# A change to a kernel

A Trainium2 kernel in raw Bass. Each change is traced through the code before it is run; then its result is given, and at the end why.

## The inputs

From the reference program:

~~~python
kernel_name = 'mk_cond_seq_d2_seqx_r4_d7c5d6'
~~~

The reference program's inputs, by name, type and shape:

~~~text
x: float32 [64, 64, 512]
itok_B_17_1546: int32 [64]
itok_B_1_2: int32 [64]
_lenS: int32 [64]
L0_cond_Wq: float32 [512, 512]
L0_cond_Wk: float32 [512, 512]
L0_cond_Wv: float32 [512, 512]
L0_cond_Wp: float32 [512, 512]
L0_cond_bp: float32 [512]
L0_cond_cW1: float32 [512, 2048]
L0_cond_cb1: float32 [2048]
L0_cond_cW2: float32 [2048, 512]
L0_cond_cb2: float32 [512]
L0_cond_mW1: float32 [1024, 2048]
L0_cond_mb1: float32 [2048]
L0_cond_mW2: float32 [2048, 512]
L0_cond_mb2: float32 [512]
L1_cond_W_down: float32 [3, 512, 256]
L1_cond_b_down: float32 [3, 256]
L1_cond_W_up: float32 [3, 256, 512]
L1_cond_b_up: float32 [3, 512]
L1_cond_gamma: float32 [3, 512]
L1_cond_beta: float32 [3, 512]
~~~

## The kernel

This version passes the check below. Parts that the changes do not touch are left out, as marked.

~~~python
from contextlib import ExitStack
import concourse.bass as bass
from concourse import mybir
P = 128
F32 = mybir.dt.float32
F32R = mybir.dt.float32r
I32 = mybir.dt.int32
ALU = mybir.AluOpType
ACT = mybir.ActivationFunctionType
AX_X = mybir.AxisListType.X
B, S, D = 64, 64, 512
H = 4 * D
R, KD = 3, 256
TOK = 512
NT = B * S // TOK
BT = TOK // S
DC = D // P
JH = H // P
NP = TOK // P
SCALE = float(D) ** -0.5
# ... lines 21 to 24 left out
P1, P5, P7, P6, P2, P4, P3 = range(7)
FORM = (0, 2, 4, 5, 1, 3, 6)
BANK = (0, 3, 2, 1, 0, 2, 3)
RHS = ({P1: (0, 1), P2: (2, 3), P3: (6, 7), P5: (8, 9), P7: (10, 11), P6: (12, 13), P4: (4, 5)},
       {P1: (0, 2), P2: (1, 3), P3: (4, 8), P5: (5, 9), P7: (6, 10), P6: (7, 11), P4: (12, 13)})
# ... lines 30 to 49 left out
PRE_W = (1, 1, 1, 1, 1, 1, 1, 0)
def pre_block(Q, place):
    s, r = divmod(Q, 2 * NQ)
    q = r - NQ
    pre = PRE_X if s + 1 < NS else PRE_W
    if q < 0 or place < 3 - pre[q]:
        return None
    return 2 * DC * s + sum(pre[:q]) + place - (3 - pre[q])
LATE = B - 2 * BT
NG = 2 * R
NPAIR = B // 2 + R // 2
NSLOT = 2 * NPAIR
SLOTS_KNOWN = 8 + (2 * NG + 3) + NG + 11
UNROLL = 4
CB1, MB1, BP, CB2, MB2 = 0, JH, 2 * JH, 2 * JH + DC, 2 * JH + 2 * DC
NBIAS = 2 * JH + 3 * DC
def program(nc, xT, xk, w1c, w1m, w2c, w2m, wqT, wkT, wvT, wp, bias, target, role,
            wd, wu, bd, bu, gamma, beta, out):
    wa_dram = nc.dram_tensor("wa_blocks", (2 * DC, P, D), F32).ap()
    z_dram = nc.dram_tensor("z_by_batch", (B, P, DC * S), F32).ap()
    cf_dram = nc.dram_tensor("cms", (NT, P, DC, TOK), F32).ap()
    wu_dram = nc.dram_tensor("wu_halves", (2, P, R * (KD // P) * D), F32).ap()
    bd_dram = nc.dram_tensor("bd_halves", (2, R * KD), F32).ap()
    x_dram = nc.dram_tensor("x_halves", (NT, 2, P, DC, TOK), F32).ap()
    ctx = ExitStack()
    with ctx:
        def sb(name, shape, dt=F32, on=ctx):
            return on.enter_context(nc.sbuf_tensor(name, shape, dt))
        def sem(name):
            return ctx.enter_context(nc.semaphore(name))
        def f32(ap):
            return ap.bitcast(F32)
        def hl(name, shape, on=ctx):
            return sb(name + "_hi", shape, F32R, on), sb(name + "_lo", shape, F32R, on)
        bias_sb = sb("bias_sb", [P, NBIAS])
        ident = sb("ident", [P, P])
        iota_p = sb("iota_p", [P, DC])
        iota_f = sb("iota_f", [P, NSLOT])
        ohb = sb("ohb", [P, DC, B])
        first_t = sb("first_t", [1, NPAIR], I32)
        second_t = sb("second_t", [1, NPAIR], I32)
        role_t = sb("role_t", [1, NPAIR], I32)
        bucol = sb("bucol", [P, R, DC])
        mhalf = sb("mhalf", [P, 1])
# ... lines 94 to 99 stand in the diff
        rinv = sb("rinv", [P, 1])
        pe_ = sb("p_exp", [P, P])
        pn = sb("p_norm", [P, P])
        tgt_i = sb("tgt_i", [P, B], I32)
        tgt_f = sb("tgt_f", [P, B])
        with ExitStack() as l1_rows:
            gam = sb("gam", [P, R, D], on=l1_rows)
            bet = sb("bet", [P, R, D], on=l1_rows)
            yo = sb("yo", [P, UNROLL, D], on=l1_rows)
            yg = sb("yg", [P, 2, D], on=l1_rows)
        w1_hi, w1_lo = hl("w1", [P, RING, D])
        wr = sb("w1_blocks", [P, 7, D])
        wd_st = wr[:, 0:6, :].rearrange("p (r h) n -> p r (h n)", h=2)
        w2_st = sb("w2_st", [P, 2, D])
        with ExitStack() as at_pre:
            pt_hl = sb("pt_hi_lo", [P, 2, P], F32R, at_pre)
            s_sb = sb("s_sb", [P, S], on=at_pre)
        pre_x = sb("pre_x", [P, TOK])
        pre_hi = sb("pre_hi", [P, TOK], F32R)
        with ExitStack() as sorting:
            role_i = sb("role_i", [B, 1], I32, sorting)
# ... lines 121 to 124 left out
            before = sb("before", [B, B], on=sorting)
# ... lines 126 to 137 left out
            slots = sb("slots", [1, 3, NPAIR, 2], on=sorting)
            empty = sb("empty", [1, NPAIR, 2], on=sorting)
            fill = sb("fill", [1, 3, NPAIR], on=sorting)
            pick = sb("pick", [1, 3, NPAIR], on=sorting)
# ... lines 142 to 158 left out
        f1 = sb("f1", [P, DC, TOK])
# ... lines 160 to 164 left out
        with ExitStack() as at_af:
            zr = sb("z_rest", [P, DC, TOK], on=at_af)
            zc = sb("z_cms", [P, DC, TOK], on=at_af)
            with ExitStack() as at_l1:
                wd_hi, wd_lo = hl("wd", [P, R, DC, KD], at_l1)
                zs = sb("zs", [P, 4, 2, DC, S], on=at_l1)
# ... lines 171 to 232 left out
        pt_mm, pt_hi_s, pt_lo_s = sem("pt_mm"), sem("pt_hi_ready"), sem("pt_lo_ready")
        o_mm, o_part, o_sum, o_hi, o_lo = sem("output_mm"), sem("output_part"), sem("output_summed"), sem("output_hi"), sem("output_lo")
        x2_in, zr_in, zc_in, zc2_in = sem("x_t2_for_sum"), sem("x_t1_for_z"), sem("c_t1_for_z"), sem("c_t2_for_z")
        rest_s, z1_s, z1_ready, z2_s, z2_ready = sem("z1_rest"), sem("z1_unclipped"), sem("z1_ready"), sem("z2_unclipped"), sem("z2_ready")
        z1_stored, z2_stored, last_stored = sem("z1_stored"), sem("z2_stored"), [sem("last_z1_stored"), sem("last_z2_stored")]
        const_in, const_s, pool_c = sem("constants_loaded"), sem("dve_constants"), sem("pool_constants")
        ohb_s, zero_p = sem("onehot_bias"), sem("p_exp_zeroed")
        qk_loaded = [sem(f"wq_wk_loaded{k}") for k in range(DC)]
        wv_loaded, wp_loaded = sem("wv_loaded"), sem("wp_loaded")
        qw_hi, qw_lo = sem("projection_hi"), sem("projection_lo")
        wa_mm, wa_out, wa_stored = sem("product_mm"), sem("product_out"), [sem("qk_stored"), sem("vp_stored")]
        sort_in, sort_v, sort_mm, sorted_s = sem("roles_loaded"), sem("sort_vector"), sem("sort_mm"), sem("order_ready")
        wd_loaded, wd_hi_s, wd_lo_s = sem("down_loaded"), sem("down_hi"), sem("down_lo")
        wu_in = sem("up_halves_in")
        brow_zero, row_in, bu_loaded = sem("bias_rows_zeroed"), sem("bias_rows_in"), sem("up_bias_loaded")
        gb_loaded, ones_s, mhalf_s = sem("gamma_beta_loaded"), sem("ones_ready"), sem("minus_half")
        zl = [sem(f"z_loaded{k}") for k in range(4)]
        zh_s, zl_s, zf_s = sem("z_hi_split"), sem("z_lo_split"), sem("z_plus_bias")
# ... lines 251 to 257 stand in the diff
            return bias_sb[:, col:col + 1]
        def slot_free(w):
            s, r = divmod(w - RING, QW)
            if r < DC:
                return proj_mm, 4 * DC * s + DC + r + 1
            if r < 2 * DC:
                return proj_mm, 4 * DC * (s + 1)
            if r < 2 * DC + NP_A:
                return plain_s, NP_A * s + (C12 if r < 2 * DC + 2 else C22) + 1
            q, k = divmod(r - 2 * DC - NP_A, 7)
            return prod[k], (2 * NQ - 1) * s + q + 1
        def width(g):
            return slice(0, D if g % 2 else D // 2)
        def raw_done(Q):
            s, r = divmod(Q, 2 * NQ)
            return 16 * (6 * NQ * s + (2 * (r + 1) if r < NQ else 2 * NQ + 4 * (r - NQ + 1)))
        block = ctx.enter_context(nc.Block())
        @block.sync
# ... lines 276 to 282 stand in the diff
            sp.dma_start(x_st2[:], xT[1]).then_inc(x_loaded, 16)
            sp.dma_start(role_i[:], role).then_inc(sort_in, 16)
            sp.dma_start(bias_sb[:], bias).then_inc(const_in, 16)
            with nc.allow_non_contiguous_dma("a table of 12 columns, once"):
                for r in range(R):
                    sp.dma_start(bucol[:, r, :], bu[0, r].rearrange("(c p) -> p c", p=P)).then_inc(bu_loaded, 16)
            sp.dma_start(tgt_i[:], target.to_broadcast([P, B])).then_inc(const_in, 16)
            sp.wait_ge(wa_out, DC)
            sp.dma_start(wa_dram[0:DC].rearrange("j p n -> p j n"), wr[:, 0:DC, :]).then_inc(wa_stored[0], 16)
            sp.wait_ge(wa_out, 2 * DC)
            sp.dma_start(wa_dram[DC:2 * DC].rearrange("j p n -> p j n"), h1_tile[:]).then_inc(wa_stored[1], 16)
            def load_wa(s, i):
                k = i % 6
                sp.dma_start(wr[:, k, :], wa_dram[i]).then_inc(wa_in[k], 16)
            def load_blocks(Q):
                q = Q % NQ
                for side in range(2):
                    rows = slice(2 * side, 2 * side + 2)
                    if Q % (2 * NQ) < NQ:
# ... lines 302 to 314 left out
            for s in range(NS):
# ... lines 316 to 327 left out
                for r in range(2 * NQ):
# ... lines 329 to 335 left out
                    elif r == 2 * NQ - 2 and s + 1 < NS:
# ... lines 337 to 339 left out
                    elif r == 2 * NQ - 2:
                        sp.dma_start(wd_st, wd.rearrange("p r k n -> p r (k n)")).then_inc(wd_loaded, 16)
                    if r == NQ - 1:
                        for i, c in enumerate(OB):
                            sp.wait_ge(c1_s, DC * s + i + 1)
                            sp.dma_start(cf_dram[2 * s, :, c, :], f1[:, c, :]).then_inc(c1_stored[c], 16)
                        for i, c in enumerate(OB):
                            sp.wait_ge(part_s, 4 * Q + i + 1)
                            sp.dma_start(cf_dram[2 * s + 1, :, c, :], f2[:, c, :]).then_inc(c2_stored[c], 16)
            def store_z(t, tile, stored):
                sp.dma_start(z_dram[t * BT:(t + 1) * BT].rearrange("b p f -> p b f"),
                            tile[:].rearrange("p c n -> p (c n)").rearrange("p (b f) -> p b f", b=BT)
                            ).then_inc(stored, 16)
            def batch_of(table, n):
                return sp.value_load(table[0:1, n:n + 1], min_val=0, max_val=B - 1)
            def load_z(n, slot):
                batches_ = [batch_of(table, n) for table in (first_t, second_t)]
                if n >= 4:
                    sp.wait_ge(zl_s, n - 3)
                    sp.wait_ge(zf_s, n - 3)
                for k, b in enumerate(batches_):
                    sp.dma_start(zs[:, slot, k, :, :].rearrange("p c s -> p (c s)"),
                                 z_dram[bass.ds(b, 1)].rearrange("o p f -> (o p) f")).then_inc(zl[slot], 16)
# ... lines 363 to 372 stand in the diff
            sp.wait_ge(z2_stored, (NS - 1) * 16)
            sp.wait_ge(prod[P3], (2 * NQ - 1) * NS)
            sp.wait_ge(pre_stored, 32 * (2 * DC * (NS - 1) + 2 * R + 1))
            load_z(0, 0)
            sp.wait_ge(brow_zero, 1)
            sp.dma_start(f32(brow[0:2]).rearrange("p r n -> p (r n)"), bd_dram).then_inc(row_in, 16)
            load_z(1, 1)
            for n in range(2, 4):
# ... lines 381 to 386 stand in the diff
                load_z(n + 4, n)
            def unit(m, u, load):
                if load:
                    load_z(m + 6, (u + 2) % 4)
                if m:
                    store_second(m - 1, u + UNROLL - 1)
            for m in range(NPAIR):
                if m == 4 * UNROLL + 1:
                    sp.wait_ge(last_stored[0], 16)
                    sp.wait_ge(last_stored[1], 16)
                unit(m, m, m + 6 < NPAIR)
                if m == 4:
                    sp.wait_ge(z1_ready, DC * NS)
                    store_z(NT - 2, h2_tile, last_stored[0])
# ... lines 401 to 409 stand in the diff
            nc.gpsimd.memset(before[:], 1.0).then_inc(pool_c, 1)
            nc.gpsimd.memset(mhalf[:], -0.5).then_inc(mhalf_s, 1)
            pool.wait_ge(pool_c, 2)
            pool.wait_ge(mhalf_s, 1)
            nc.gpsimd.affine_select(out=ident[:], in_=ident[:], compare_op=ALU.not_equal, fill=1.0,
                                    base=0, pattern=[[-1, P]], channel_multiplier=1).then_inc(pool_c, 1)
            nc.gpsimd.affine_select(out=before[:], in_=before[:], compare_op=ALU.is_gt, fill=0.0,
                                    base=0, pattern=[[1, B]], channel_multiplier=-1).then_inc(pool_c, 1)
            nc.gpsimd.iota(iota_p[:], pattern=[[P, DC]], base=0, channel_multiplier=1,
                           allow_small_or_imprecise_dtypes=True).then_inc(pool_c, 1)
            nc.gpsimd.iota(iota_f[:], pattern=[[1, NSLOT]], base=0, channel_multiplier=0,
                           allow_small_or_imprecise_dtypes=True).then_inc(pool_c, 1)
            nc.gpsimd.iota(even[:], pattern=[[2, B // 2]], base=0, channel_multiplier=0,
                           allow_small_or_imprecise_dtypes=True).then_inc(pool_c, 1)
            def load_x_halves(t):
                pool.dma_start(f32(xs[t % 2][:]), x_dram[t].rearrange("h p c n -> p h c n")).then_inc(x_in[t % 2], 16)
            def pass_block(b, src, hi, lo):
                if b:
# ... lines 428 to 452 left out
            for s in range(NS):
# ... lines 454 to 478 left out
                else:
                    pool.wait_ge(prod[P3], last)
                    nc.gpsimd.memset(f32(brow[:]), 0.0).then_inc(brow_zero, 1)
                pool.wait_ge(rest_s, DC * (s + 1))
                pool.dma_start(zc[:], cf_dram[2 * s + 1]).then_inc(zc2_in, 16)
                if s + 1 < NS:
                    pool.wait_ge(z1_ready, DC * (s + 1))
                    store_z(2 * s, h2_tile, z1_stored)
            def inverse_std(n, slot):
                pool.wait_ge(ve_s, n + 1)
                nc.gpsimd.tensor_tensor(rstd[:, slot:slot + 1], veps[:, slot:slot + 1], mhalf[:],
                                        ALU.pow).then_inc(rstd_s, 1)
            def store_first(n, u):
                b = pool.value_load(first_t[0:1, bass.ds(n, 1)], min_val=0, max_val=B - 1)
                dst = out[bass.ds(b, 1)].rearrange("o s d -> (o s) d")
                pool.wait_ge(yo_s, n + 1)
                pool.dma_start(dst, yo[0:S, u % UNROLL, :]).then_inc(a_stored[u % UNROLL], 16)
            inverse_std(0, 0)
# ... lines 497 to 504 stand in the diff
                    return k, pair.index(i)
        def place(k, h):
            buf, c = {P1: (f1, h), P2: (f1, h + 2), P3: (f2, h + 2), P5: (f1, h), P7: (f2, h), P6: (f2, h + 2),
                      P4: (f1, h + 2)}[k]
            return buf[:, c, :]
        def differences(i):
            return sum(table(1, n)[0] in (P5, P7, P6, P4) for n in range(i + 1))
        def hidden_src(Q, which):
            if which == C11:
                return GB[Q // NQ % 2][0][:]
            return {C21: f1[:, 1, :], C22: f1[:, 0, :], C12: pc[:, Q % 2, :]}[which]
        def hidden_dst(which):
            tile, j = {C11: (h1_hi, 0), C21: (h1_hi, 1), C12: (h2_hi, 0), C22: (h2_hi, 1)}[which]
            lo = h1_lo if tile is h1_hi else h2_lo
            return tile[:, j, :], lo[:, j, :]
        def half_f32(gi):
            if gi % (8 * NQ) < 4 or gi % (4 * NQ) == 0:
                return pc[:, 1 - gi % 2, :]
# ... lines 523 to 528 stand in the diff
                nc.scalar.copy(wk_hl[:, 0, k, :], f1[:, k, :]).then_inc(qw_hi, 1)
            act.wait_ge(wv_loaded, 16)
            act.wait_ge(wp_loaded, 16)
            act.wait_ge(qw_lo, 2 * DC)
            for k in range(DC):
                nc.scalar.copy(wv_hl[:, 0, k, :], h1_tile[:, k, :]).then_inc(qw_hi, 1)
                nc.scalar.copy(wp_hi[:, k, :], h2_tile[:, k, :]).then_inc(qw_hi, 1)
            def split_x(t):
                act.wait_ge(*((x_loaded, 16 * t) if t else (x0_loaded, 16)))
                for c in range(DC):
                    nc.scalar.copy(xs[t][:, 0, c, :], x_sts[t][:, c, :]).then_inc(x_hi_s, 1)
            def ring_hi(w, src, cols):
                if w >= RING:
                    act.wait_ge(*slot_free(w))
                nc.scalar.copy(w1_hi[:, w % RING, cols], src).then_inc(w1_hi_s, 1)
            def split_a(s, i):
                if s == 0:
                    act.wait_ge(wa_out, DC if i < DC else 2 * DC)
                    src = wr[:, i, :] if i < DC else h1_tile[:, i - DC, :]
# ... lines 548 to 555 left out
            def split_q(Q, k):
                cols = width(Q // NQ)
                if k in (0, 4, 5):
                    act.wait_ge(raw_in, raw_done(Q))
                else:
                    act.wait_ge(sums_s, 4 * (nth(Q) - 1) + {1: 2, 2: 1, 3: 3, 6: 4}[k])
                ring_hi(ring_q(Q, k), wr[:, FORM[k], cols], cols)
            def split_next(Q, k):
                s, r = divmod(Q, 2 * NQ)
                if r < 2 * NQ - 1:
                    split_q(Q + 1, k)
                elif s + 1 < NS:
                    split_a(s + 1, k)
            def split_w2(Q, j):
# ... lines 570 to 572 left out
                elif Q:
# ... lines 574 to 601 left out
            def gelu_plain(s, which):
# ... lines 603 to 608 left out
                elif s:
                    act.wait_ge(hlo_s, 4 * Q)
                gelu_of(Q, which, PLAIN[which][:])
            def form(g, i):
# ... lines 613 to 616 left out
                elif k == P3:
# ... lines 618 to 627 left out
            def quad(Q):
                q = Q % NQ
                if Q % (2 * NQ) == 1:
                    copy_p1(Q)
                    split_q(Q, P3)
                    gelu(Q, C11)
                elif q:
# ... lines 635 to 638 left out
                    split_q(Q, P3)
# ... lines 640 to 658 left out
            def softmax(m):
# ... lines 660 to 662 left out
                for k in range(2):
                    r = slice(k * S, (k + 1) * S)
# ... lines 665 to 685 left out
            def output(m):
# ... lines 687 to 692 left out
                for h in range(2):
                    act.wait_ge(o_mm, 2 * m + h + 1)
                    for c in range(2):
                        ins = nc.scalar.activation((f1, f2)[p // NP][:, 2 * h + c, cols], o_parts(o_bank(h))[:, c, 0],
                                                   ACT.Identity, bias=bcol(BP + 2 * h + c))
                    ins.then_inc(o_part, 1)
            def output_hi(m):
# ... lines 700 to 705 left out
                nc.scalar.copy(a_form[:, DC * t:DC * (t + 1), 0, cols], (f1, f2)[t][:, :, cols]).then_inc(o_hi, 1)
            def attention(s):
# ... lines 708 to 753 left out
                split_q(Q + 1, 0)
                form_a(s, 2)
                form_a(s, 3)
                split_q(Q + 1, 1)
                gelu_plain(s, C22)
                form_a(s, 4)
                form_a(s, 5)
                split_q(Q + 1, 2)
                split_q(Q + 1, 3)
                gelu_plain(s, C12)
                split_q(Q + 1, 4)
                split_q(Q + 1, 5)
                form_a(s, 6)
                form_a(s, 7)
            def stage_c(s):
                for q in range(1, NQ):
                    quad(2 * NQ * s + q)
                Q = 2 * NQ * s + NQ
                tail(Q - 1)
                for i in range(9):
                    form(2 * s + 1, i)
# ... lines 775 to 783 stand in the diff
                tail(2 * NQ * s + 2 * NQ - 1)
            def split_z(n, u):
                if n < 2:
                    act.wait_ge(bu_loaded, 16 * R)
                    act.wait_ge(sorted_s, 3)
                slot = u % 4
                act.wait_ge(zl[slot], (n - slot) * 8 + 32)
                src = zs[:, slot].rearrange("p k c s -> p c k s")
                nc.scalar.copy(z_hi[:, u % 2].rearrange("p c (k s) -> p c k s", k=2), src).then_inc(zh_s, 1)
                r = act.value_load(role_t[0:1, bass.ds(n, 1)], min_val=0, max_val=R - 1)
                for c in range(DC):
                    ins = nc.scalar.activation(zf[:, slot, c, :].rearrange("p (k s) -> p k s", k=2), src[:, c],
                                               ACT.Identity, bias=bucol[:, bass.ds(r, 1), c])
                ins.then_inc(zf_s, 1)
            split_x(0)
            for j in (1, 3):
                act.wait_ge(wa_mm, j + 1)
                nc.scalar.copy(wr[:, 0:DC, j * P:(j + 1) * P],
# ... lines 802 to 815 left out
            act.wait_ge(prod[P3], (2 * NQ - 1) * NS)
            act.wait_ge(wd_loaded, 16)
            for j in range(R):
                nc.scalar.copy(wd_hi[:, j].rearrange("p k n -> p (k n)"), wd_st[:, j, :]).then_inc(wd_hi_s, 1)
            split_z(0, 0)
            split_z(1, 1)
            def gelu_pair(n, slot):
                act.wait_ge(d_mm, n + 1)
                nc.scalar.activation(hs[:, slot, :], d_ps[slot][:, 0:KD], ACT.Gelu).then_inc(hgelu_s, 1)
            def unit(n, u, z, d):
                act.wait_ge(ht_mm, n + 1)
                nc.scalar.copy(ht_hi[:, u % 2, :], ht_ps[u % 2][:, 0:KD]).then_inc(ht_hi_s, 1)
                if z:
                    split_z(n + 2, u + 2)
                if d:
                    gelu_pair(n + 1, (u + 1) % 2)
            gelu_pair(0, 0)
            for n in range(2):
# ... lines 834 to 844 stand in the diff
            nc.vector.memset(ones[:], 1.0).then_inc(const_s, 1)
            dve.wait_ge(pool_c, 7)
            def split_projection(n, lo, hi, src):
                dve.wait_ge(qw_hi, n + 1)
                nc.vector.tensor_tensor(lo, src, f32(hi), ALU.subtract).then_inc(qw_lo, 1)
            nc.vector.memset(ones2f[:], 1.0).then_inc(ones_s, 1)
            dve.wait_ge(ones_s, 1)
            nc.vector.tensor_copy(ones2[:], ones2f[:]).then_inc(ones_s, 1)
            for k in range(DC):
                split_projection(2 * k, t1[:, 1, k, :], t1[:, 0, k, :], f2[:, k, :])
                split_projection(2 * k + 1, wk_hl[:, 1, k, :], wk_hl[:, 0, k, :], f1[:, k, :])
            for k in range(DC):
                split_projection(2 * DC + 2 * k, wv_hl[:, 1, k, :], wv_hl[:, 0, k, :], h1_tile[:, k, :])
                split_projection(2 * DC + 2 * k + 1, wp_lo[:, k, :], wp_hi[:, k, :], h2_tile[:, k, :])
            def onehot_bias():
                dve.wait_ge(const_in, 32)
                nc.vector.tensor_copy(tgt_f[:], tgt_i[:]).then_inc(const_s, 1)
                dve.wait_ge(const_s, 2)
                for c in range(DC):
                    nc.vector.tensor_scalar(ohb[:, c, :], tgt_f[:], iota_p[:, c:c + 1], bcol(CB2 + c),
                                            ALU.is_equal, ALU.add).then_inc(ohb_s, 1)
# ... lines 866 to 870 left out
            def sort_groups():
                dve.wait_ge(sort_in, 16)
                link(nc.vector.tensor_copy(role_f[:], role_i[:]))
                link(nc.vector.tensor_scalar(role_f[:], role_f[:], 0.0, float(R - 1), ALU.max, ALU.min))
                link(nc.vector.tensor_copy(batch_f[:, 0:1], iota_p[0:B, 0:1]))
                link(nc.vector.memset(batch_f[:, 1:2], 1.0))
                link(nc.vector.tensor_copy(batch_f[:, 2:3], role_f[:]))
                link(nc.vector.tensor_scalar(group_f[:], batch_f[:, 0:1], float(LATE), float(R), ALU.is_ge, ALU.mult))
                link(nc.vector.tensor_tensor(group_f[:], group_f[:], role_f[:], ALU.add))
                link(nc.vector.tensor_scalar(onehot[:], iota_f[0:B, 0:NG], group_f[:], None, ALU.is_equal))
            def sort_halves():
                dve.wait_ge(sort_mm, 2)
                link(nc.vector.tensor_scalar(count[:, 0:R], sort_bank[0:B, NG:NG + R], -1.0, None, ALU.add))
                for r in range(NG):
                    if r == R:
                        link(nc.vector.scalar_tensor_tensor(out=spare[:], in0=half[:, 0:R], scalar=-2.0, in1=count[:, 0:R],
                                                            op0=ALU.mult, op1=ALU.add))
                        link(nc.vector.scalar_tensor_tensor(out=count[:, R:NG], in0=spare[:], scalar=1.0,
                                                            in1=sort_bank[0:B, NG + R:2 * NG], op0=ALU.add, op1=ALU.add))
                    link(nc.vector.tensor_scalar(flags[:], even[:], count[:, r:r + 1], None, ALU.is_lt))
                    link(nc.vector.reduce_sum(half[:, r:r + 1], flags[:], AX_X))
            def sort_starts():
                link(nc.vector.memset(start[:, 0:1], 0.0))
                for r in range(1, NG):
                    link(nc.vector.scalar_tensor_tensor(out=start[:, r:r + 1], in0=half[:, r - 1:r], scalar=2.0,
                                                        in1=start[:, r - 1:r], op0=ALU.mult, op1=ALU.add))
            def sort_slots():
                link(nc.vector.tensor_tensor(rank_r[:], sort_bank[0:B, 0:NG], start[:], ALU.add))
                link(nc.vector.scalar_tensor_tensor(out=rank_r[:, R:NG], in0=spare[:], scalar=1.0, in1=rank_r[:, R:NG],
                                                    op0=ALU.add, op1=ALU.add))
                link(nc.vector.scalar_tensor_tensor(out=moved[:], in0=half[:, 0:R], scalar=-2.0,
                                                    in1=sort_bank[0:B, 0:R], op0=ALU.mult, op1=ALU.add))
                link(nc.vector.tensor_scalar(moved[:], moved[:], 0.0, None, ALU.is_ge))
                link(nc.vector.tensor_tensor(shift[:], start[:, R:NG], start[:, 0:R], ALU.subtract))
                link(nc.vector.scalar_tensor_tensor(out=shift[:], in0=half[:, 0:R], scalar=-2.0, in1=shift[:],
                                                    op0=ALU.mult, op1=ALU.add))
                link(nc.vector.tensor_tensor(shift[:], shift[:], moved[:], ALU.mult))
                link(nc.vector.tensor_tensor(rank_r[:, 0:R], rank_r[:, 0:R], shift[:], ALU.add))
                link(nc.vector.tensor_tensor(rank_r[:], rank_r[:], onehot[:], ALU.mult))
                link(nc.vector.reduce_sum(rank[:], rank_r[:], AX_X))
                link(nc.vector.tensor_scalar(slot1[:], iota_f[0:B, :], rank[:], None, ALU.is_equal))
            def sort_pairs():
                dve.wait_ge(sort_mm, 3)
                link(nc.vector.tensor_copy(slots[:].rearrange("o v n k -> o (v n k)"), slots_bank[0:1, 64:64 + 3 * NSLOT]))
                link(nc.vector.tensor_scalar(empty[:], slots[:, 1], -1.0, 1.0, ALU.mult, ALU.add))
                for v, w in ((0, 0), (2, 1)):
                    link(nc.vector.tensor_scalar(fill[:, w], empty[:, :, 0], slots[:, v, 0, 0:1], None, ALU.mult))
                    link(nc.vector.tensor_tensor(pick[:, w], fill[:, w], slots[:, v, :, 0], ALU.add))
                link(nc.vector.tensor_tensor(fill[:, 2], empty[:, :, 1], pick[:, 0], ALU.mult))
                link(nc.vector.tensor_tensor(pick[:, 2], fill[:, 2], slots[:, 0, :, 1], ALU.add))
                nc.vector.tensor_copy(first_t[:], pick[:, 0]).then_inc(sorted_s, 1)
                nc.vector.tensor_copy(role_t[:], pick[:, 1]).then_inc(sorted_s, 1)
                nc.vector.tensor_copy(second_t[:], pick[:, 2]).then_inc(sorted_s, 1)
# ... lines 924 to 940 left out
            def split_q(Q, k):
                cols = width(Q // NQ)
                ring_lo(ring_q(Q, k), wr[:, FORM[k], cols], cols)
            def split_next(Q, k):
                s, r = divmod(Q, 2 * NQ)
                if r < 2 * NQ - 1:
                    split_q(Q + 1, k)
                elif s + 1 < NS:
                    split_a(s + 1, k)
            def weight_sums(Q):
# ... lines 951 to 955 left out
                nc.vector.tensor_tensor(a21, a21, a22, ALU.add).then_inc(sums_s, 1)
# ... lines 957 to 964 left out
            def batches(ap):
                return ap.rearrange("p (b s) -> p b s", s=S)
            def target_bias(t, c):
                return ohb[:, c, t * BT:(t + 1) * BT].unsqueeze(2).to_broadcast([P, BT, S])
            def part(Q, i):
# ... lines 970 to 973 left out
                if q:
                    dve.wait_ge(part_s, 4 * (Q - 1) + i + 1)
                    ins = nc.vector.tensor_tensor(f2[:, c, :], bank[:], f2[:, c, :], ALU.add)
                elif g % 2:
                    dve.wait_ge(x2_in, 16 * (s + 1))
                    ins = nc.vector.scalar_tensor_tensor(out=f2[:, c, :], in0=bank[:], scalar=bcol(MB2 + c),
                                                         in1=f2[:, c, :], op0=ALU.add, op1=ALU.add)
                else:
# ... lines 982 to 984 left out
                    ins = nc.vector.tensor_tensor(batches(f2[:, c, :]), batches(bank[:]), target_bias(2 * s + 1, c), ALU.add)
                ins.then_inc(part_s, 1)
            def cms1(s, i):
# ... lines 988 to 993 left out
                nc.vector.tensor_tensor(batches(f1[:, c, :]), batches(TB[0][c][:]), target_bias(2 * s, c),
                                        ALU.add).then_inc(c1_s, 1)
# ... lines 996 to 1002 left out
            def sum_p6(Q):
                dve.wait_ge(p1_s, nth(Q))
                dve.wait_ge(prod[P6], nth(Q))
                nc.vector.tensor_tensor(pc[:, Q % 2, :], pc[:, Q % 2, :], GB[Q // NQ % 2][1][:],
                                        ALU.add).then_inc(sum_s, 1)
            def sum_p7(Q):
# ... lines 1009 to 1013 left out
                nc.vector.tensor_tensor(f1[:, 0, :], pc[:, Q % 2, :], GB[Q // NQ % 2][2][:], ALU.add).then_inc(sum_s, 1)
            def block22(Q):
                dve.wait_ge(sum_s, sums_before(Q) + 2)
                dve.wait_ge(prod[P5], nth(Q))
                nc.vector.tensor_tensor(f1[:, 0, :], f1[:, 0, :], GB[Q // NQ % 2][3][:], ALU.add).then_inc(sum_s, 1)
            def block21(Q):
                dve.wait_ge(prod[P4], nth(Q))
                nc.vector.tensor_tensor(f1[:, 1, :], pc[:, Q % 2, :], GB[Q // NQ % 2][2][:], ALU.add).then_inc(sum_s, 1)
            def block12(Q):
                dve.wait_ge(prod[P3], nth(Q))
                nc.vector.tensor_tensor(pc[:, Q % 2, :], pc[:, Q % 2, :], GB[Q // NQ % 2][3][:],
                                        ALU.add).then_inc(sum_s, 1)
            def subtract(k, h):
                b11, b21, b12, b22 = f1[:, h, :], f1[:, h + 2, :], f2[:, h, :], f2[:, h + 2, :]
                out_, in0, in1 = {P5: (b11, b12, b11), P7: (b12, b22, b12), P6: (b22, b22, b11), P4: (b21, b21, b22)}[k]
                nc.vector.tensor_tensor(out_, in0, in1, ALU.subtract).then_inc(diff_s, 1)
            def difference(s, i):
                k, h = table(1, i)
                last_part, made = 4 * (2 * NQ * s + NQ - 1), 8 * (2 * s + 1)
                if k == P5:
                    dve.wait_ge(c1_stored[h], 16 * (s + 1))
                    dve.wait_ge(part_s, last_part + 1 + 2 * h)
                if k == P7:
                    dve.wait_ge(c2_stored[h], 16 * (s + 1))
                    dve.wait_ge(part_s, last_part + 2 + 2 * h)
                if k == P6:
                    dve.wait_ge(c2_stored[h + 2], 16 * (s + 1))
                    dve.wait_ge(diff_s, made + differences(RHS[1][P5][h]))
                if k == P4:
                    dve.wait_ge(c1_stored[h + 2], 16 * (s + 1))
                    dve.wait_ge(diff_s, made + differences(RHS[1][P6][h]))
                subtract(k, h)
# ... lines 1046 to 1066 left out
            def quad(Q):
# ... lines 1068 to 1078 left out
                if q:
                    split_q(Q, P3)
# ... lines 1081 to 1120 left out
            def row_max(m):
                dve.wait_ge(s_mm, m + 1)
                parts = s_parts(s_bank(m)).rearrange("p h n -> p n h")
                for k in range(2):
                    r = slice(k * S, (k + 1) * S)
# ... lines 1126 to 1130 left out
                nc.vector.tensor_scalar(nmx[:], mx[:], -SCALE, None, ALU.mult).then_inc(nmx_s, 1)
# ... lines 1132 to 1147 left out
            def output(m):
                p = m % (2 * NP)
                for h in range(2):
                    dst = (f1, f2)[p // NP][:, 2 * h:2 * h + 2, p % NP * P:(p % NP + 1) * P]
                    dve.wait_ge(o_part, 2 * m + h + 1)
                    nc.vector.tensor_tensor(dst, o_parts(o_bank(h))[:, :, 1], dst, ALU.add).then_inc(o_sum, 1)
            def output_lo(m):
# ... lines 1155 to 1158 left out
                nc.vector.tensor_tensor(part_[:, :, 1], (f1, f2)[t][:, :, cols], f32(part_[:, :, 0]),
# ... lines 1160 to 1165 left out
            def rest(s, c):
# ... lines 1167 to 1169 left out
                nc.vector.tensor_tensor(zr[:, c, :], zr[:, c, :], zc[:, c, :], ALU.add).then_inc(rest_s, 1)
            def z1_sum(s, c):
                dve.wait_ge(t1_mm, 2 * NQ * (s + 1))
                dve.wait_ge(rest_s, DC * s + c + 1)
                nc.vector.scalar_tensor_tensor(out=zr[:, c, :], in0=TB[1][c][:], scalar=bcol(MB2 + c),
                                               in1=zr[:, c, :], op0=ALU.add, op1=ALU.add).then_inc(z1_s, 1)
# ... lines 1176 to 1181 left out
            def z2_sum(s, c):
# ... lines 1183 to 1185 left out
                nc.vector.tensor_tensor(f2[:, c, :], f2[:, c, :], zc[:, c, :], ALU.add).then_inc(z2_s, 1)
# ... lines 1187 to 1190 left out
            def attention(s):
# ... lines 1192 to 1262 left out
                split_q(Q + 1, 0)
                form_a(s, 2)
                form_a(s, 3)
                split_q(Q + 1, 1)
# ... lines 1267 to 1271 left out
                split_q(Q + 1, 2)
                split_q(Q + 1, 3)
                difference_a(s, 6)
                difference_a(s, 7)
                split_q(Q + 1, 4)
                split_q(Q + 1, 5)
                form_a(s, 6)
                form_a(s, 7)
            def stage_c(s):
# ... lines 1281 to 1283 left out
                tail(Q)
                for i in range(DC):
                    cms1(s, i)
                for i in range(DC):
                    form(s, i)
                for i in range(DC):
                    part(Q, i)
                difference(s, 5)
                form(s, 4)
                difference(s, 6)
                form(s, 5)
                difference(s, 7)
                form(s, 6)
                difference(s, 9)
                form(s, 7)
                form(s, 8)
                difference(s, 10)
                form(s, 9)
                difference(s, 11)
# ... lines 1303 to 1314 stand in the diff
                tail(2 * NQ * s + 2 * NQ - 1)
            def split_z(n, u):
                dve.wait_ge(zh_s, n + 1)
                pair = (slice(None), u % 2)
                nc.vector.tensor_tensor(z_lo[pair].rearrange("p c (k s) -> p c k s", k=2),
                                        zs[:, u % 4].rearrange("p k c s -> p c k s"),
                                        f32(z_hi[pair]).rearrange("p c (k s) -> p c k s", k=2),
                                        ALU.subtract).then_inc(zl_s, 1)
            sort_groups()
            for j in (0, 2):
                dve.wait_ge(wa_mm, j + 1)
                nc.vector.tensor_copy(wr[:, 0:DC, j * P:(j + 1) * P],
                                      X[j][:].rearrange("p (j n) -> p j n", j=DC)).then_inc(wa_out, 1)
            for c in range(DC):
                split_x(0, c)
            for i in range(DC):
                split_a(0, i)
            sort_halves()
            for j in (0, 2):
# ... lines 1334 to 1367 left out
            def moments(n, slot):
                nc.vector.bn_aggr(mv[:, slot], st6[:]).then_inc(mv_s, 1)
                dve.wait_ge(mv_s, n + 1)
                nc.vector.tensor_scalar(veps[:, slot:slot + 1], mv[:, slot, 1:2], LN_EPS, None, ALU.add).then_inc(ve_s, 1)
            def of_role(table, r):
                return table[:, bass.ds(r, 1), :].rearrange("p o d -> p (o d)")
            def centre(n, u, r):
                if n == 0:
                    dve.wait_ge(gb_loaded, 32)
                nc.vector.scalar_tensor_tensor(out=yg[:, u % 2, :], in0=u_ps[u % 4][:], scalar=mv[:, u % 2, 0:1],
                                               in1=of_role(gam, r), op0=ALU.subtract, op1=ALU.mult).then_inc(yg_s, 1)
            def scale_shift(n, u, r, reuse):
                if reuse:
                    dve.wait_ge(b_stored[u % 4], (n - u % 4) * (16 // UNROLL))
                dve.wait_ge(yg_s, n + 1)
                dve.wait_ge(rstd_s, n + 1)
                nc.vector.scalar_tensor_tensor(out=yo[:, u % 4, :], in0=yg[:, u % 2, :], scalar=rstd[:, u % 2:u % 2 + 1],
                                               in1=of_role(bet, r), op0=ALU.mult, op1=ALU.add).then_inc(yo_s, 1)
            def unit(n, u, z, tail, reuse):
                if tail:
                    r = dve.value_load(role_t[0:1, bass.ds(n - 1, 1)], min_val=0, max_val=R - 1)
                    stats(n - 1, u - 1)
                    dve.wait_ge(st_s, n)
                dve.wait_ge(ht_hi_s, n + 1)
                nc.vector.tensor_tensor(ht_lo[:, u % 2, :], ht_ps[u % 2][:, 0:KD], f32(ht_hi[:, u % 2, :]),
                                        ALU.subtract).then_inc(ht_lo_s, 1)
                if tail:
                    moments(n - 1, (u - 1) % 2)
                    centre(n - 1, u - 1, r)
                if z:
# ... lines 1398 to 1403 stand in the diff
                    z1_sum(s, n + 2)
                elif n < 4:
                    z1_clip(s, 2 * n - 4)
                    z1_clip(s, 2 * n - 3)
                elif n < 4 + DC:
# ... lines 1409 to 1414 stand in the diff
            dve.wait_ge(st_s, NPAIR)
            moments(last, last % 2)
            centre(last, last, r)
            scale_shift(last, last, r, True)
        @block.tensor
        def _(pe):
            def mm3(ps, w, x, first, last, more=False):
                nc.tensor.matmul(ps, w[0], x[0], start=first, stop=False, skip_group_check=more)
                nc.tensor.matmul(ps, w[0], x[1], start=False, stop=False, skip_group_check=more)
                return nc.tensor.matmul(ps, w[1], x[0], start=False, stop=last, skip_group_check=more)
            def halves(tile, k, cols=slice(None)):
                return tile[:, 0, k, cols], tile[:, 1, k, cols]
            def ring(w, k):
                cols = slice(k * P, (k + 1) * P)
                return w1_hi[:, w % RING, cols], w1_lo[:, w % RING, cols]
            def weight_product(banks, lhs, rhs, ready, at={}):
                for k in range(DC):
                    if k in at:
# ... lines 1433 to 1456 left out
            def query(s, i):
# ... lines 1458 to 1460 left out
                elif i < 2:
# ... lines 1462 to 1477 left out
            def scores(m):
# ... lines 1479 to 1485 left out
                elif s:
# ... lines 1487 to 1502 left out
            def output(m):
# ... lines 1504 to 1508 left out
                elif p == 0:
# ... lines 1510 to 1519 left out
            def plain(s, which):
# ... lines 1521 to 1526 left out
                elif which == C12:
                    pe.wait_ge(v_lo_s, 2 * NP * (s + 1))
                elif s:
# ... lines 1530 to 1533 left out
                for i in range(2):
                    for h in range(2):
                        x = a_form[:, ((B12, RHS[0][P3]) if t else (RHS[0][P1], RHS[0][P2]))[i][h]]
# ... lines 1537 to 1603 left out
            def add_products(Q, js):
                sums = 5 * (nth(Q) - 1)
                for k, seen in ((P2, (p1_s, nth(Q))), (P4, (sum_s, sums + 2)), (P3, (sum_s, sums + 3))):
# ... lines 1607 to 1627 left out
            def second2(Q, Q_now):
# ... lines 1629 to 1632 left out
                for j in range(2):
                    for i in range(4):
                        if j == 0 and Q_now != Q:
                            pe.wait_ge(*seen[i])
                        elif j == 0:
# ... lines 1638 to 1647 left out
            def first_quad_m(s):
# ... lines 1649 to 1673 left out
                ring_ready(Q, P3)
                pe.wait_ge(sum_s, sums + 3)
                product(Q, P3, (0, 1, 2, 3))
# ... lines 1677 to 1695 left out
            def pair_role(n):
                return pe.value_load(role_t[0:1, bass.ds(n, 1)], min_val=0, max_val=R - 1)
            def rows(ap, r):
                return ap[:, bass.ds(r, 1)].rearrange("p o n -> p (o n)")
# ... lines 1700 to 1738 left out
            for n in range(NPAIR):
                if n + 1 < NPAIR:
                    r_next = pair_role(n + 1)
                turn(n, n)
                if n + 1 < NPAIR:
# ... lines 1744 to 1746 left out
def kernel(**inputs):
# ... lines 1748 to 1757 left out
    arrays = {
# ... lines 1759 to 1765 left out
        "wkT": rows(a["Wk"].T),
        "wvT": rows(a["Wv"].T),
        "wp": rows(a["Wp"]),
        "bias": np.concatenate([a[n].reshape(-1, P).T for n in ("cb1", "mb1", "bp", "cb2", "mb2")], axis=1),
# ... lines 1770 to 1780 left out
    args = [nc.dram_tensor(n, v.shape, mybir.dt.from_np(v.dtype), kind="ExternalInput").ap() for n, v in arrays.items()]
    out = nc.dram_tensor("out", (B, S, D), F32, kind="ExternalOutput").ap()
# ... lines 1783 to 1785 left out
~~~

## The check

Each version is built for the chip and then run in the instruction-level simulator with its race detector on. The run must end, and the outputs must be finite and agree with the reference within bounds. A version can fail by a data race, a semaphore race, a deadlock, NaN or inf, wrong values, a read of memory that it has not written, or a refusal by the build. The simulator fills memory that was never written with NaN and refuses most reads of bytes that still belong to an earlier tile. The race detector takes semaphore waits and drains, with what follows from them, as order. Queue order serves between TensorE's matmuls and transposes, except in the row-tile case below; on another engine it does not order a compute instruction's write after an earlier compute instruction's read, whatever the distance. It also counts as data races, when nothing orders them, two engines on one PSUM bank and 32-partition quadrant, reads included; two matmuls from different row tiles of one tiling mode into one bank and quadrant; and two Pool instructions in which different Q7 cores both read or both write the same 16 partitions, the cores being counted from each operand's start partition. A wait on an engine's compute instruction covers its earlier compute instructions. Most reads of SBUF or PSUM bytes last written under another tensor's name are refused, padding included.

## Change 1, to the kernel above

~~~diff
--- before.py
+++ after.py
@@ -94,6 +94,9 @@
         ones2f = sb("ones2f", [P, P])
         ones2 = sb("ones2", [P, P], F32R)
         warm = sb("gelu_table", [P, 1])
+        last_b = sb("last_batches", [P, 1])
+        row_s = sb("row_in_batch", [P, 1])
+        last_rows = sb("last_rows", [P, 1], I32)
         mx = sb("mx", [P, 1])
         nmx = sb("nmx", [P, 1])
         rs = sb("rs", [P, 1])
@@ -251,7 +254,7 @@
         d_mm, hgelu_s, ht_mm, ht_hi_s, ht_lo_s = sem("down_mm"), sem("down_gelu"), sem("ht_mm"), sem("ht_hi_ready"), sem("ht_lo_ready")
         u_mm, st_s, mv_s, ve_s = sem("up_mm"), sem("stats"), sem("mean_var"), sem("var_eps")
         rstd_s, yg_s, yo_s = sem("rstd"), sem("times_gamma"), sem("row_ready")
-        last_a = sem("last_first_stored")
+        last_in, rows_s, last_pair = sem("last_batches_in"), sem("last_rows_ready"), sem("last_pair_stored")
         a_stored = [sem(f"first_stored{k}") for k in range(UNROLL)]
         b_stored = [sem(f"second_stored{k}") for k in range(UNROLL)]
         def bcol(col):
@@ -276,7 +279,8 @@
         def _(sp):
             for k in range(DC):
                 sp.dma_start(f2[:, k, :], wqT[:, k, :]).then_inc(qk_loaded[k], 16)
-                sp.dma_start(f1[:, k, :], wkT[:, k, :]).then_inc(qk_loaded[k], 16)
+                if k:
+                    sp.dma_start(f1[:, k, :], wkT[:, k, :]).then_inc(qk_loaded[k], 16)
             sp.dma_start(h1_tile[:], wvT).then_inc(wv_loaded, 16)
             sp.dma_start(h2_tile[:], wp).then_inc(wp_loaded, 16)
             sp.dma_start(x_st[:], xT[0]).then_inc(x0_loaded, 16)
@@ -363,10 +367,7 @@
             def store_second(n, u):
                 b = batch_of(second_t, n)
                 dst = out[bass.ds(b, 1)].rearrange("o s d -> (o s) d")
-                if n == NPAIR - 1:
-                    sp.wait_ge(last_a, 16)
-                else:
-                    sp.wait_ge(a_stored[u % UNROLL], 16 * (n // UNROLL + 1))
+                sp.wait_ge(a_stored[u % UNROLL], 16 * (n // UNROLL + 1))
                 sp.dma_start(dst, yo[S:2 * S, u % UNROLL, :]).then_inc(b_stored[u % UNROLL], 16)
             sp.wait_ge(sorted_s, 3)
             sp.wait_ge(z1_stored, (NS - 1) * 16)
@@ -381,6 +382,9 @@
                 load_z(n, n)
             for h, half in enumerate((wu_hi, wu_lo)):
                 sp.dma_start(f32(half[:]).rearrange("p r k n -> p (r k n)"), wu_dram[h]).then_inc(wu_in, 16)
+            for k in range(2):
+                sp.dma_start(last_b[k * S:(k + 1) * S, :], pick[0:1, 2 * k, NPAIR - 1:NPAIR].to_broadcast([S, 1])
+                             ).then_inc(last_in, 16)
             sp.dma_start(gam[:], gamma.to_broadcast([P, R, D])).then_inc(gb_loaded, 16)
             sp.dma_start(bet[:], beta.to_broadcast([P, R, D])).then_inc(gb_loaded, 16)
             for n in range(2):
@@ -401,9 +405,8 @@
                 if m == 4 + 2 * DC:
                     sp.wait_ge(z2_ready, DC * NS)
                     store_z(NT - 1, h1_tile, last_stored[1])
-            store_second(NPAIR - 1, NPAIR - 1)
             for u in range(UNROLL):
-                sp.wait_ge(b_stored[u], 16 * ((NPAIR - 1 - u) // UNROLL + 1))
+                sp.wait_ge(b_stored[u], 16 * ((NPAIR - 2 - u) // UNROLL + 1))
         @block.gpsimd
         def _(pool):
             nc.gpsimd.memset(ident[:], 0.0).then_inc(pool_c, 1)
@@ -497,8 +500,13 @@
             for n in range(NPAIR - 1):
                 store_first(n, n)
                 inverse_std(n + 1, (n + 1) % 2)
+            pool.wait_ge(rows_s, 3)
+            pool.wait_ge(yo_s, NPAIR)
+            pool.indirect_dma_start(out.rearrange("b s d -> (b s) d"), bass.IndirectOffsetOnAxis(ap=last_rows[:], axis=0),
+                                    yo[:, (NPAIR - 1) % UNROLL, :], None).then_inc(last_pair, 16)
             for u in range(UNROLL):
                 pool.wait_ge(a_stored[u], 16 * ((NPAIR - 2 - u) // UNROLL + 1))
+            pool.wait_ge(last_pair, 16)
         def table(g, i):
             for k, pair in RHS[g % 2].items():
                 if i in pair:
@@ -523,6 +531,7 @@
             return f1[:, 2 + gi % 2, :]
         @block.scalar
         def _(act):
+            act.dma_start(f1[:, 0, :], wkT[:, 0, :]).then_inc(qk_loaded[0], 16)
             for k in range(DC):
                 act.wait_ge(qk_loaded[k], 32)
                 nc.scalar.copy(t1[:, 0, k, :], f2[:, k, :]).then_inc(qw_hi, 1)
@@ -775,9 +784,9 @@
                 copy_p1(Q)
                 for i in range(9, 12):
                     form(2 * s + 1, i)
+                split_q(Q, P3)
                 for i in range(12, NF):
                     form(2 * s + 1, i)
-                split_q(Q, P3)
             def stage_m(s):
                 for q in range(NQ, 2 * NQ):
                     quad(2 * NQ * s + q)
@@ -834,11 +843,6 @@
                 unit(n, n, True, True)
             for n in range(2, NPAIR):
                 unit(n, n, n + 2 < NPAIR, n + 1 < NPAIR)
-            b = act.value_load(first_t[0:1, NPAIR - 1:NPAIR], min_val=0, max_val=B - 1)
-            act.wait_ge(yo_s, NPAIR)
-            act.dma_start(out[bass.ds(b, 1)].rearrange("o s d -> (o s) d"),
-                          yo[0:S, (NPAIR - 1) % UNROLL, :]).then_inc(last_a, 16)
-            act.wait_ge(last_a, 16)
         @block.vector
         def _(dve):
             nc.vector.memset(pe_[:], 0.0).then_inc(zero_p, 1)
@@ -1303,12 +1307,12 @@
                 form(s, 10)
                 difference(s, 12)
                 form(s, 11)
+                difference(s, 13)
+                split_q(Q + 1, P3)
                 sum_p6(Q + 1)
                 sum_p7(Q + 1)
-                difference(s, 13)
                 form(s, 12)
                 form(s, 13)
-                split_q(Q + 1, P3)
             def stage_m(s):
                 for q in range(NQ, 2 * NQ):
                     quad(2 * NQ * s + q)
@@ -1398,6 +1402,14 @@
                     split_z(n + 2, u + 2)
                 if tail:
                     scale_shift(n - 1, u - 1, r, reuse)
+            def last_pair_rows():
+                nc.vector.tensor_scalar(row_s[:], iota_p[:, 0:1], float(S), -float(S), ALU.is_ge, ALU.mult).then_inc(rows_s, 1)
+                dve.wait_ge(rows_s, 1)
+                nc.vector.tensor_tensor(row_s[:], row_s[:], iota_p[:, 0:1], ALU.add).then_inc(rows_s, 1)
+                dve.wait_ge(rows_s, 2)
+                dve.wait_ge(last_in, 32)
+                nc.vector.scalar_tensor_tensor(out=last_rows[:], in0=last_b[:], scalar=float(S), in1=row_s[:],
+                                               op0=ALU.mult, op1=ALU.add).then_inc(rows_s, 1)
             for n in range(NPAIR):
                 unit(n, n, n + 2 < NPAIR, n > 0, n > UNROLL)
                 if n < 2:
@@ -1409,6 +1421,8 @@
                     z2_sum(s, n - 4)
                 elif n < 4 + 2 * DC:
                     z2_clip(s, n - 4 - DC)
+                elif n == 4 + 2 * DC:
+                    last_pair_rows()
             last = NPAIR - 1
             r = dve.value_load(role_t[0:1, last:last + 1], min_val=0, max_val=R - 1)
             stats(last, last)
~~~

### Trace

1. The hunks, in order.
- Allocations: `last_b` and `row_s`, F32 [P,1], and `last_rows`, I32 [P,1].
- Semaphores: `last_a` goes; `last_in`, `rows_s`, `last_pair` come.
- SP start: the load of `f1[:, 0, :]` leaves SP.
- `store_second`: the special case for n = NPAIR-1 goes.
- SP before the pair loop: two DMAs read `pick` into the halves of `last_b`, incrementing `last_in`.
- SP end: no store of pair 32, and the final counts of `b_stored` change.
- Pool: an indirect store of pair 32 through `last_rows`, incrementing `last_pair`.
- ACT start: the load of `f1[:, 0, :]`.
- ACT `split_q(Q, P3)` moves ahead of forms 12 and 13.
- ACT end: the direct store of pair 32 is removed.
- DVE: `difference(s, 13)` and `split_q(Q + 1, P3)` move ahead of the two sums.
- DVE: `last_pair_rows` is added, called at n = 12.

2. Constants: B = 64 and R = 3, so NPAIR = 32 + 1 = 33 and the last pair is 32. `NF` covers forms 0 to 13, since `RHS[1]` ends with P4: (12, 13).

3. First load. Does `qk_loaded[0]` still mean both halves? SP adds 16 and ACT adds 16, and the only printed wait is `act.wait_ge(qk_loaded[k], 32)`. 32 is the sum of both full increments, so no partial mix of the two DMAs meets it. The bytes of `f1[:, 0, :]` are fresh at the start. Closed by that wait.

4. Store counts. `unit(m, ...)` calls `store_second(m - 1, ...)` for m = 1..32, giving pairs 0..31. Pair 0 waits `a_stored[0]` ≥ 16, pair 15 waits `a_stored[3]` ≥ 64, pair 31 waits `a_stored[3]` ≥ 128. Pool's `store_first` runs n = 0..31, eight per slot, so 128 is reached. The final SP wait is 16 * ((31 - u) // 4 + 1) = 128 for every u, and each slot has eight second stores. No count is left short.

5. Reuse of `yo`. Pair 32 uses slot 0. `scale_shift` waits `b_stored[0]` ≥ 32 * 4 = 128, that is pairs 0, 4, ..., 28, and each second store itself waited for its first store. Pool then waits `yo_s` ≥ 33, which covers all 128 partitions of the slot. `last_a` has no printed use left: its SP wait, ACT increment and ACT wait go together.

6. Row arithmetic. For p = 0, 63, 64, 127 the first instruction gives 0, 0, -64, -64; adding `iota_p` gives 0, 63, 0, 63. `last_b` times 64 plus that is the flat row of `out`, at most 4095, exact in fp32 and in the int32 output. `rows_s` steps 1, 2, 3 with waits between, and Pool waits 3. Inputs are SBUF, all starting at partition 0. Correct if `last_b` is correct.

7. Indirect store. Can indices repeat? `fill[:, 2]` is `empty[:, :, 1]` times `pick[:, 0]`, so a half-empty pair names the same batch twice, and an empty pair names slot 0's batch twice. The Trainium skill's DMA page says a repeated scatter row keeps one writer's data. Both halves load the same batch with the same role and go through the same operations, so either writer leaves the same values. For an empty pair, pair 0's stores of that batch were awaited through slot 0 (step 5). Whether the race detector takes a scatter as touching the whole of `out`, while pairs 29 to 31 may be in flight, is not printed. The values hold; that point stays a modest risk.

8. ACT move. `split_q(Q, P3)` waits for `sums_s` at 4 * (nth(Q) - 1) + 4 and for `slot_free(w)`. Could the freed slot need form 12 or 13, those of P4? `RING` and `ring_q` are left out. In `slot_free` the weights come seven per quad with P3 last, so a ring of six is freed by this quad's P1, and a ring of seven or more by the previous quad. `copy_p1(Q)` already stands before the new place. Only a ring so short that P3's slot is freed by P4 would make a cycle with forms 12 and 13. PE's order in `first_quad_m` is also mostly left out, so nothing printed shows a deadlock.

9. DVE move. `difference(s, 13)` is P4 with h = 1: it writes `f1[:, 3, :]` and reads `f2[:, 3, :]`. `sum_p6` touches `pc`; the printed write of `sum_p7` is `f1[:, 0, :]`. They do not overlap. The order among differences, 12 then 13, is unchanged, so `diff_s` counts keep their meaning. The `sum_s` sequence also stays in order. The early split reads `wr` and writes the low ring.

10. The source of `last_b`. The DMA reads `pick[0:1, 2 * k, NPAIR - 1:NPAIR]`, rows 0 and 2, the first and second batch. `sp.wait_ge(sorted_s, 3)` follows the last writes to `pick`, since DVE increments `sorted_s` after them. The write is therefore ordered before the read. Does it still hold those bytes when read?

11. `pick` is made as `sb("pick", [1, 3, NPAIR], on=sorting)` inside `with ExitStack() as sorting:`. That stack closes before `f1 = sb("f1", ...)` at the outer indentation, so later tensors may be given its addresses. The same device places `w1_hi` over `gam`/`bet` and `pre_x` over `pt_hl`. Before the change, the last use of `pick` was the copies into `first_t`, `role_t` and `second_t`, which live in `ctx`.

12. The time of the new read: on SP it follows `sp.wait_ge(prod[P3], (2 * NQ - 1) * NS)`, `z2_stored`, four calls of `load_z` and the two `wu` loads. The P3 products of all stages have run. The buffers allocated after `sorting` that serve those stages have been written many times. From the shapes that are printed or implied, the sorting tensors come to more than 3 KB per partition with `pick` near the end, well within the span of one [P, DC, TOK] tile of 8192 bytes.

13. Could the neighbour over `pick` be untouched by then? `f1` itself may be ruled out as direct overlay: `sp.dma_start(role_i[:], role)` and Pool's early `memset(before[:], ...)` have no wait against the early `f1` loads. Lines 142 to 158 are left out, and they hold the actual neighbour. That the sort buffers were put in a closing scope means their bytes serve something else afterwards; a main-stage tensor there would be written before this DMA. Its bytes then stand under another name, and the read is refused. The exact overlay is not printed, so this is likely rather than proved.

14. Weighing. Counts, row arithmetic and early load close. The ring moves and the scatter's race treatment are lesser risks. The strongest fault is the late read of `pick` after its scope has ended and its space been handed on. If the overlay holds, it occurs on every schedule, before any output of pair 32. The forecast is a read of bytes that belong to another tensor.

Verdict before the run: it reads memory that it has not written, or goes out of bounds (chance of passing: 36 in 100).

### Result

The version was refused by the build.

~~~text
ValueError: Cannot broadcast partition dimension for SBTensorHandle or PSumTensorHandle
  line 1797, in kernel: program(nc, *args, out)
  line 278, in program: @block.sync
  line 386, in _: sp.dma_start(last_b[k * S:(k + 1) * S, :], pick[0:1, 2 * k, NPAIR - 1:NPAIR].to_broadcast([S, 1])
~~~

## Trying a fix

The message says that an SBUF source cannot be broadcast over partitions. Line 386 calls `to_broadcast([S, 1])` on `pick[0:1, 2 * k, NPAIR - 1:NPAIR]`: one partition is asked to serve as 64. The added load in the SP program set this off. The printed broadcasts that stay, such as `target` and `gamma`, start from kernel arguments in DRAM.

A repair has to put the two batch numbers in DRAM, wait until both stores have landed, and broadcast from there. The same load has a second weakness: steps 11 to 13 found `pick` past its scope, so its bytes likely serve another tensor. `first_t` and `second_t` live in `ctx` and hold the same numbers as I32. They can be loaded into `last_rows` and converted into `last_b` by DVE, which needs no further SBUF tensor.

~~~diff
--- before.py
+++ after.py
@@ -70,4 +70,5 @@
     cf_dram = nc.dram_tensor("cms", (NT, P, DC, TOK), F32).ap()
     wu_dram = nc.dram_tensor("wu_halves", (2, P, R * (KD // P) * D), F32).ap()
+    last_dram = nc.dram_tensor("last_pair_batches", (2, 1), I32).ap()
     bd_dram = nc.dram_tensor("bd_halves", (2, R * KD), F32).ap()
     x_dram = nc.dram_tensor("x_halves", (NT, 2, P, DC, TOK), F32).ap()
@@ -383,6 +384,9 @@
             for h, half in enumerate((wu_hi, wu_lo)):
                 sp.dma_start(f32(half[:]).rearrange("p r k n -> p (r k n)"), wu_dram[h]).then_inc(wu_in, 16)
+            for k, table in enumerate((first_t, second_t)):
+                sp.dma_start(last_dram[k:k + 1, :], table[0:1, NPAIR - 1:NPAIR]).then_inc(last_in, 16)
+            sp.wait_ge(last_in, 32)
             for k in range(2):
-                sp.dma_start(last_b[k * S:(k + 1) * S, :], pick[0:1, 2 * k, NPAIR - 1:NPAIR].to_broadcast([S, 1])
+                sp.dma_start(last_rows[k * S:(k + 1) * S, :], last_dram[k:k + 1, :].to_broadcast([S, 1])
                              ).then_inc(last_in, 16)
             sp.dma_start(gam[:], gamma.to_broadcast([P, R, D])).then_inc(gb_loaded, 16)
@@ -501,5 +505,5 @@
                 store_first(n, n)
                 inverse_std(n + 1, (n + 1) % 2)
-            pool.wait_ge(rows_s, 3)
+            pool.wait_ge(rows_s, 4)
             pool.wait_ge(yo_s, NPAIR)
             pool.indirect_dma_start(out.rearrange("b s d -> (b s) d"), bass.IndirectOffsetOnAxis(ap=last_rows[:], axis=0),
@@ -1408,5 +1412,7 @@
                 nc.vector.tensor_tensor(row_s[:], row_s[:], iota_p[:, 0:1], ALU.add).then_inc(rows_s, 1)
                 dve.wait_ge(rows_s, 2)
-                dve.wait_ge(last_in, 32)
+                dve.wait_ge(last_in, 64)
+                nc.vector.tensor_copy(last_b[:], last_rows[:]).then_inc(rows_s, 1)
+                dve.wait_ge(rows_s, 3)
                 nc.vector.scalar_tensor_tensor(out=last_rows[:], in0=last_b[:], scalar=float(S), in1=row_s[:],
                                                op0=ALU.mult, op1=ALU.add).then_inc(rows_s, 1)
~~~

The broadcast now starts from DRAM, and its source tensors are never released. SP stores two words, waits for `last_in` at 32 and loads; DVE waits for 64, which counts all four DMAs. The new copy raises the last count of `rows_s` to 4, and Pool waits for that. No SBUF tensor or semaphore is added. What remains is what the refusal hid: the scatter's form, its repeated rows against the race detector, and the two moved splits. Chance of passing: 66 in 100.

The patched version passed the check.

The run bears out that a DRAM source may be broadcast over partitions, and it shows no second fault; the patched version was not run on a chip. The patch cures the fault for the check. `sp.wait_ge(last_in, 32)` also holds back the loads of `gam` and `bet`, which do not depend on it. DRAM is not the only route, as the try has it: 64 copies of one partition each for each half would need no broadcast either; that was not tried. Not every printed broadcast that stays starts in DRAM: `ohb[:, c, t * BT:(t + 1) * BT].unsqueeze(2)` is SBUF, stretched along the free side. That `pick` was stale remains likely, not shown.

## Why change 1 failed

The rule that decides the case comes from the message: the builder refuses to stretch dim 0 of an SBUF or PSUM tensor. The message gives the refusal, not its reason.

Before the change no such source was needed. `batch_of` and `act.value_load` read the last pair's batches into registers, and each half was stored with a plain dynamic address.

On a chip. The build refuses this version, so no program exists and nothing reaches a chip.

The trace in hindsight. Step 10 quoted the operand `pick[0:1, 2 * k, NPAIR - 1:NPAIR]` without its `.to_broadcast([S, 1])` and asked only whether the bytes were written and still there. Whether an SBUF source may be stretched over 64 partitions was never tested.

Steps 11 to 13 built a stale read of `pick` from its closed scope. Step 14 made it the strongest fault and forecast a refused read; the refusal that came was the builder's, for the broadcast. The build stopped before any run, and the tensor that may lie over `pick` is in left-out lines, so the stale read was not tested; the patched version reads `first_t` and `second_t`, held in `ctx`, and so does not have it.

Step 6's row arithmetic, which it made conditional on `last_b`, stands in the patched version, which gave right values. Step 7's worry about the scatter is answered for the checker only: the patched version keeps the same indirect store. The moved `split_q(Q, P3)` of step 8 and the early split of step 9 also stand in the patched version, so they were not faults for the check.

To carry over. When a change adds a DMA whose source uses `to_broadcast`, check which memory the source is in and which dimension grows: here the builder refused to stretch dim 0 of an SBUF tensor, while the same broadcast from DRAM was accepted.
